# A change to a kernel

A Trainium2 kernel in raw Bass. Each change is traced through the code before it is run; then its result is given, and at the end why.

## The inputs

From the reference program:

~~~python
kernel_name = 'mk_vit_tower_cls_d1_tok_img1024_r4_911b40'
~~~

The reference program's inputs, by name, type and shape:

~~~text
x: float32 [32, 3, 256, 256]
cls_tok: float32 [1, 1, 256]
L0_tok_scharr: float32 [2, 1, 3, 3]
L0_attn_W1: float32 [256, 1024]
L0_attn_b1: float32 [1024]
L0_attn_W2: float32 [256, 256]
L0_attn_b2: float32 [256]
L0_attn_gamma: float32 [256]
L0_attn_beta: float32 [256]
L0_ffn_r1_w: float32 [128, 262]
L0_ffn_r1_b: float32 [128]
L0_ffn_r2_w: float32 [32, 128]
L0_ffn_w_up: float32 [32, 1024, 256]
L0_ffn_w_down: float32 [32, 256, 512]
L0_ffn_a_up: float32 [16, 256, 256]
L0_ffn_a_down: float32 [16, 256, 128]
~~~

## The kernel

This version passes the check below. Parts that the changes do not touch are left out, as marked.

~~~python
from contextlib import ExitStack
import numpy as np
import concourse.bass as bass
from concourse import mybir
P = 128
C3 = 3
D = 256
R = 256
S = R + 1
H = 16
DH = D // H
NE = 32
HID = 128
NST = 8
INTER = 512
# ... lines 16 to 22 stand in the diff
OOB = 1 << 20
CI = 0
CSH = CI + 128
CMK = CSH + 192
CMV = CMK + 256
CBE = CMV + 512
CLE = CBE + 128
CIE = CLE + 128
CSB = CIE + 32
# ... lines 32 to 44 stand in the diff
    c = np.zeros((P, NC_), np.float32)
    p = np.arange(P)
    c[:, CI:CI + 128] = np.eye(128)
    for dy in range(3):
# ... lines 49 to 61 left out
    c[:, CIE:CIE + 32] = np.arange(32) - 64
    c[:, CSB] = e * SLOTS - 1 - OOB
    jn = nb // 4
    for t in range(nb):
        c[t, CTK + t // jn] = 1
        c[t, CTJ + t % jn] = 1
# ... lines 68 to 85 stand in the diff
    f32, f32r, bf16, i32 = mybir.dt.float32, mybir.dt.float32r, mybir.dt.bfloat16, mybir.dt.int32
    ALU, ACT, AX = mybir.AluOpType, mybir.ActivationFunctionType, mybir.AxisListType
    NT = 2 * NB
    NTOK = NB * S
    JN = NB // 4
    CH = JN * S
    ctx = ExitStack()
    with ctx:
        names = set()
        def sb(name, shape, dt=f32):
            return ctx.enter_context(nc.sbuf_tensor(name, shape, dt))
        def sem(name):
            assert name not in names
            names.add(name)
# ... lines 100 to 106 stand in the diff
        ident = cst[:, CI:CI + 128]
        stats8 = sb("stats8", [P, 2, NST])
        n05 = sb("n05", [P, 6])
        r1b_c = sb("r1b_c", [P, 1])
        r2w_sb = sb("r2w_sb", [P, NE])
        slot_token = sb("slot_token", [P, 3 * NE], i32)
        pre_cls = sb("pre_cls", [P, P])
        ph1 = ExitStack()
        def s1(name, shape, dt=f32):
            return ph1.enter_context(nc.sbuf_tensor(name, shape, dt))
# ... lines 117 to 139 left out
        spare = s1("spare", [1, 1])
        sq = s1("sq", [P, 2, 2])
        ps_s = [ctx.enter_context(nc.psum_tensor(f"ps_s{i}", [P, 2, 2, D], f32)) for i in range(2)]
        ps_av = [ctx.enter_context(nc.psum_tensor(f"ps_av{i}", [P, 512], f32)) for i in range(2)]
        ps_f = [ctx.enter_context(nc.psum_tensor(f"ps_f{i}", [P, 512], f32)) for i in range(2)]
        def wait(eng, s, value):
            if isinstance(value, int) and value <= 0:
                return
            eng.wait_ge(s, value)
        def mm3(o, lhs, rhs, first, last):
            lh, ll = lhs
            rh, rl = rhs
            nc.tensor.matmul(o, lh, rh, start=first, stop=False)
            nc.tensor.matmul(o, ll, rh, start=False, stop=False)
            return nc.tensor.matmul(o, lh, rl, start=False, stop=last)
# ... lines 155 to 172 left out
        fill = staging.enter_context(nc.sbuf_tensor("fill", [P, 3, ROW], f32))
        loaded, r1s_loaded, filled = sem("loaded"), sem("r1s_loaded"), sem("filled")
        su_dve, su_act, su_pool, su_pe = sem("su_dve"), sem("su_act"), sem("su_pool"), sem("su_pe")
        with nc.Block() as block:
            loads = [
                (cst[:, :], consts), (w1f, w1.rearrange("(k p) n -> p k n", p=P)), (w2f, w2.rearrange("(k p) n -> p k n", p=P)),
                (r1f, r1w.rearrange("(k p) n -> p k n", p=P)), (tapf, taps), (gbf, gb), (b2f, b2), (clsf, cls_rows),
                (b1uv_sb[:, :], b1uv), (b1qk_sb[:, :], b1qk), (r1b_c[:, :], r1b), (r2w_sb[:, :], r2w),
            ]
            @block.sync
            def _(sp):
# ... lines 184 to 190 stand in the diff
                sp.dma_start(r1st[0:6, :], r1s).then_inc(r1s_loaded, 16)
                sp.wait_ge(r1s_loaded, 16)
            @block.gpsimd
            def _(pool):
# ... lines 195 to 209 left out
            def _(dve):
                tally = [0]
                def link(ins):
                    tally[0] += 1
                    ins.then_inc(su_dve, 1)
                    dve.wait_ge(su_dve, tally[0])
                dve.wait_ge(loaded, 16 * len(loads))
# ... lines 217 to 223 stand in the diff
                link(nc.vector.tensor_scalar(clsn, clsf, mv["z"][:, 0, 0:1], rs["z"][:, 0:1], ALU.subtract, ALU.mult))
                for kt in range(2):
                    nc.vector.tensor_scalar(betaf[:, kt, :], ident, 0.0, gbf[:, 2 + kt:3 + kt], ALU.mult, ALU.add)
                    last = nc.vector.tensor_scalar(w2g[:, kt, :], w2f[:, kt, :], gbf[:, kt:kt + 1], None, ALU.mult)
# ... lines 228 to 296 left out
            def _(act):
# ... lines 298 to 304 left out
                nc.scalar.activation(sccf[0:32, :], ps_av[1][0:32, 0:16], ACT.Silu).then_inc(su_act, 1)
# ... lines 306 to 333 left out
        xf = s1("xf", [P, 2, D])
# ... lines 335 to 337 left out
        x_loaded, gray_a, gray_sum, gray_hi, gray_split = (sem(n) for n in ("x_loaded", "gray_a", "gray_sum", "gray_hi", "gray_split"))
        halo_loaded, conv_done, abs_done, h0_done, h0b_done = (sem(n) for n in ("halo_loaded", "conv_done", "abs_done", "h0_done", "h0b_done"))
        stat_a, ve_a, rs_a, xn_done, xt_ps, xt_hi, xt_done = (sem(n) for n in ("stat_a", "ve_a", "rs_a", "xn_done", "xt_ps", "xt_hi", "xt_done"))
        qk_ps, qk_act, qk_hi, qk_lo, stacked, uv_ps, uv_sum, uv_act = (sem(n) for n in ("qk_ps", "qk_act", "qk_hi", "qk_lo", "stacked", "uv_ps", "uv_sum", "uv_act"))
        cls_ps, cls_act, cls_hi, cls_ready, scores, attn, av_ps, av_out = (sem(n) for n in ("cls_ps", "cls_act", "cls_hi", "cls_ready", "scores", "attn", "av_ps", "av_out"))
        va_done, va_sum, crow_done, crow_out, avt_ps, y_done = (sem(n) for n in ("va_done", "va_sum", "crow_done", "crow_out", "avt_ps", "y_done"))
        stat_z, ve_z, rs_z, z_done, zt_ps, zt_hi, zt_done, w2_ps, h2_done, h2_out = (sem(n) for n in ("stat_z", "ve_z", "rs_z", "z_done", "zt_ps", "zt_hi", "zt_done", "w2_ps", "h2_done", "h2_out"))
        stat_h, ve_h, rs_h, xf_done, xf_out, axf_done = (sem(n) for n in ("stat_h", "ve_h", "rs_h", "xf_done", "xf_out", "axf_done"))
# ... lines 346 to 388 left out
        def _(pe):
# ... lines 390 to 408 left out
            def proj_qk(n, m, kind, unit):
# ... lines 410 to 412 left out
                for a in range(2):
                    col = 512 + 256 * kind + 128 * a
# ... lines 415 to 471 left out
            def body(n, r):
# ... lines 473 to 551 left out
        def _(act):
            def body(n, r):
# ... lines 554 to 594 left out
                if has(gm):
                    act.wait_ge(x_loaded, 32 * (gm + 1))
                    wait(act, gray_split, gm)
                    nc.scalar.activation(g[:, :, :], xb[:, :, 0, :], ACT.Copy,
                                         scale=float(np.float32(GRAY[0]) / 2)).then_inc(gray_a, 1)
# ... lines 600 to 631 left out
        def _(dve):
# ... lines 633 to 651 left out
            def body(n, r):
# ... lines 653 to 748 left out
                if has(d):
                    dve.wait_ge(rs_h, d + 1)
                    wait(dve, xft_ps, d)
                    wait(dve, xf_out, 32 * d)
# ... lines 753 to 758 left out
                    nc.vector.tensor_scalar(sq[:, :, 0:1], mv["x"][:, :, 1:2], float(D) / (D - 1), None, ALU.mult).then_inc(mean_sq, 1)
# ... lines 760 to 763 left out
                if has(c):
                    av_read(2)
                    wait(dve, crow_out, 16 * c)
                    nc.vector.tensor_copy(crow[0:1, :], ps_av[0][0:1, 256:512]).then_inc(crow_done, 1)
# ... lines 768 to 773 left out
                if has(d):
# ... lines 775 to 780 left out
                    nc.vector.tensor_scalar(stats8[:, :, 4:5], sq[:, :, 1:2], float(D) ** 0.5, None, ALU.mult).then_inc(st_done, 1)
            steps(dve, body)
        @block.gpsimd
        def _(pool):
# ... lines 785 to 787 left out
            def body(n, r):
                a, b, c, d, e = n + 2, n + 1, n, n - 1, n - 2
                if has(d):
                    wait(pool, z_done, d)
                    rsqrt("z", ve_z, rs_z, d)
                if has(c):
                    pool.wait_ge(va_done, c + 1)
                    wait(pool, av_ps, av_count(c - 1, 2))
                    nc.gpsimd.tensor_tensor(va2[:, :], va[:, 0, :], va[:, 1, :], ALU.add).then_inc(va_sum, 1)
                if has(b):
                    for kind in range(2):
                        pool.wait_ge(qk_hi, 2 * b + kind + 1)
                        nc.gpsimd.tensor_tensor(qkl[:, 2 * kind:2 * kind + 2, :], qk[:, 2 * kind:2 * kind + 2, :],
                                                qkh[:, 2 * kind:2 * kind + 2, :].bitcast(f32), ALU.subtract).then_inc(qk_lo, 1)
                if has(a):
                    wait(pool, xn_done, a)
                    rsqrt("a", ve_a, rs_a, a)
                    pool.wait_ge(h0_done, a + 1)
                    wait(pool, h2_done, a - 3)
                    nc.gpsimd.tensor_tensor(h0b[(r + 2) % 4][:, :, :], h0[:, :, :],
                                            bias2[:, :].unsqueeze(1).to_broadcast([P, 2, D]), ALU.add).then_inc(h0b_done, 1)
                if has(d):
                    wait(pool, xf_done, d)
                    rsqrt("h", ve_h, rs_h, d)
                    pool.wait_ge(var_sq, d + 1)
                    nc.gpsimd.tensor_tensor(sq[:, :, :], sq[:, :, :], n05[:, 2:6].rearrange("p (a b) -> p a b", a=2),
                                            ALU.pow).then_inc(sq_root, 1)
            steps(pool, body)
        @block.sync
        def _(sp):
# ... lines 818 to 822 left out
            def body(n, r):
                a, b, c, d, e, gm = n + 2, n + 1, n, n - 1, n - 2, n + 3
                if isinstance(n, int) and n == -3:
                    load_x(0)
                nx = n + 4
                if has(nx) and (not isinstance(nx, int) or nx > 0):
                    load_x(nx)
                if has(b):
                    for kind, (dst, slots) in enumerate(((qs, "hhl"), (ks, "hlh"))):
                        sp.wait_ge(qk_hi, 2 * b + kind + 1)
                        sp.wait_ge(qk_lo, 2 * b + kind + 1)
                        for a2 in range(2):
                            for s, part in enumerate(slots):
                                row = 48 * a2 + 16 * s
                                o = dst[(r + 1) % 2]
                                o = o[row:row + 16, :, :] if kind == 0 else o[row:row + 16, a2, :, :]
                                sp.dma_start(o.bitcast(f32), (qkh if part == "h" else qkl)[:, 2 * kind + a2, :].bitcast(f32)).then_inc(stacked, 16)
                if has(gm):
                    wait(sp, conv_done, 2 * gm)
                    sp.wait_ge(gray_split, gm + 1)
                    for out_ap, in_ap in (
                        (halo[1:66, 0:8:2, 1:257], ghl[0:65, :, :]),
                        (halo[0:65, 1:8:2, 1:257], ghl[63:128, :, :]),
                        (halo[65:66, 1:8:4, 1:257], ghl[0:1, 1:4:2, :]),
                        (halo[0:1, 2:8:4, 1:257], ghl[127:128, 0:4:2, :]),
                    ):
                        sp.dma_start(out_ap.bitcast(f32), in_ap.bitcast(f32)).then_inc(halo_loaded, 16)
                if has(d):
                    sp.wait_ge(h2_done, d + 1)
                    for hf in range(2):
# ... lines 853 to 859 stand in the diff
                if has(c):
                    sp.wait_ge(crow_done, c + 1)
                    sp.dma_start(cls_av[bass.ds(c, 1), :], crow[0:1, :]).then_inc(crow_out, 16)
            steps(sp, body)
            sp.wait_ge(h2_out, 32 * NB)
            sp.wait_ge(xf_out, 32 * NB)
# ... lines 866 to 870 left out
            def link(ins, value=None):
                tally[0] += 1
                assert value is None or value == tally[0], (value, tally[0])
                ins.then_inc(s, 1)
                eng.wait_ge(s, tally[0])
            link.tally = tally
            return link
        TI = 2 * JN
        NQ = NT + 1
        hid = [at_all[:, 0:2].rearrange("p i a k q -> p (i a k q)"), at_all[:, 2:4].rearrange("p i a k q -> p (i a k q)"),
               h0b_all[:, :, :, :].rearrange("p i a q -> p (i a q)"), uv_all[:, :, :, :].rearrange("p i a q -> p (i a q)")]
        hid_load = [sem(f"hid_load{c}") for c in range(4)]
        hid_act = sem("hid_act")
        def tiles(k, n):
            return ps_s[k][:, :, :, :].rearrange("p a k q -> p (a k q)")[:, 0:n * NE].rearrange("p (t e) -> p t e", e=NE)
        classes = ExitStack()
        block = classes.enter_context(nc.Block())
# ... lines 888 to 893 stand in the diff
            sp.dma_start(y[B, 0, :], cls_av).then_inc(cls_load, 16)
            sp.dma_start(h0[:, 1, :], cls_rows).then_inc(cls_load, 16)
            for c in range(4):
                sp.dma_start(hid[c][:, 0:TI * P].rearrange("p (m t) -> p m t", t=R),
                             pre_dram[c * JN:(c + 1) * JN].rearrange("m p t -> p m t")).then_inc(hid_load[c], 16)
# ... lines 899 to 905 stand in the diff
            link = chain(dve, ct_dve)
            nc.vector.memset(z[:, 0, :], 0.0)
            nc.vector.memset(xf[:, 0, :], 0.0)
# ... lines 909 to 949 left out
        def _(pool):
            pool.wait_ge(ct_dve, 5)
            nc.gpsimd.tensor_tensor(rs["z"][B, 0:1], ve["z"][B, 0:1], n05[B, 0:1], ALU.pow).then_inc(ct_pool, 1)
            pool.wait_ge(ct_dve, VH_)
            nc.gpsimd.tensor_scalar(ve["h"][B, 0:1], mv["h"][B, 0, 1:2], LN_EPS, None, ALU.add).then_inc(cls_var, 1)
            pool.wait_ge(cls_var, 1)
            nc.gpsimd.tensor_tensor(rs["h"][B, 0:1], ve["h"][B, 0:1], n05[B, 0:1], ALU.pow).then_inc(ct_pool, 1)
            pool.wait_ge(ct_dve, SQ_)
            nc.gpsimd.tensor_tensor(sq[B, 0, :], sq[B, 0, :], n05[B, 2:4], ALU.pow).then_inc(ct_pool, 1)
        @block.scalar
        def _(act):
            def gelu(c):
                act.wait_ge(hid_load[c], 16)
                nc.scalar.activation(hid[c][:, 0:TI * P], hid[c][:, 0:TI * P], ACT.Gelu, bias=r1b_c[:, 0:1]).then_inc(hid_act, 1)
# ... lines 964 to 966 left out
            nc.scalar.activation(axf[B, 0, :], xf[B, 0, :], ACT.Abs).then_inc(ct_act, 1)
# ... lines 968 to 972 left out
        def _(pe):
# ... lines 974 to 993 left out
            nc.tensor.transpose(ps_av[0][0:NST, 0:128], stats8[:, 0, :], ident).then_inc(ct_pe, 1)
# ... lines 995 to 998 left out
            nc.tensor.matmul(ps_f[1][:, 256:384], r1st[:, :], stt[:, 0:128], start=False, stop=True).then_inc(ct_pe, 1)
# ... lines 1000 to 1004 left out
        WAU = 2 * 2 * INTER
        WDN = WAU + 2 * 2 * AINTER
        WCOL = WDN + 5 * D
# ... lines 1008 to 1010 left out
        up_load = [sem("up_load0"), sem("up_load1")]
        down_load = [sem("down_load0"), sem("down_load1")]
        router = ExitStack()
        def s2(name, shape, dt=f32):
            return router.enter_context(nc.sbuf_tensor(name, shape, dt))
        prob = s2("prob", [P, NQ, NE])
        work = s2("work", [P, NQ, NE])
        first = s2("first", [P, NQ, NE])
# ... lines 1019 to 1031 left out
        at_hi = [s2(f"at_hi{k}", [P, NQ, 3 * NE], bf16) for k in range(2)]
        hi_t = [s2(f"hi_t{k}", [P, NQ, 3 * NE], bf16) for k in range(2)]
        by_expert = s2("by_expert", [P, 4 * CH])
        HW = NQ * 3 * NE // 2
        hi_p = [by_expert[:, k * HW:k * HW + HW].bitcast(bf16).rearrange("p (q h) -> p q h", q=NQ) for k in range(2)]
        vacant = s2("vacant", [P, 3 * NE])
        source = s2("source", [P, 3 * NE])
        meta = s2("meta", [P, NQ, ROW - D])
# ... lines 1040 to 1063 left out
        rt_act, rt_pe, rt_dve, rt_pool, sign_done, signs, meta_out = (sem(n) for n in ("rt_act", "rt_pe", "rt_dve", "rt_pool", "sign_done", "signs", "meta_out"))
# ... lines 1065 to 1076 left out
        @block.sync
        def _(sp):
            for m in range(2):
                sp.dma_start(raw[m][:, 0:WDN], wexp[m, :, 0:WDN]).then_inc(up_load[m], 16)
# ... lines 1081 to 1089 stand in the diff
            nc.scalar.activation(prob[:, :, :], work[:, :, :], ACT.Exp).then_inc(rt_act, 1)
            def sign(b):
                act.wait_ge(rt_dve, b * PER + D_SEA)
                nc.scalar.activation(sgn[:, :], score_e[:, SCV:CH], ACT.Sign, bias=cand[:, 0:1].bitcast(f32), scale=-1.0).then_inc(sign_done, 1)
                act.wait_ge(sign_done, b + 1)
                nc.scalar.activation(above[:, SCV:CH], sgn[:, :], ACT.Sign, bias=halves[:, 0:1], scale=-1.0,
                                     accum_out=cnt_act[:, 0:1]).then_inc(signs, 1)
            sign(0)
            with act.Fori(0, (BITS - 1) // BODY) as i:
                for k in range(BODY):
# ... lines 1100 to 1106 stand in the diff
            for i in range(TI):
                last = nc.tensor.transpose(banks[i // 4][:, 128 * (i % 4):128 * (i % 4) + 128],
                                           score_t[:, 4 * i:4 * i + 4, :].rearrange("p c e -> p (c e)"), ident)
            last.then_inc(rt_pe, 1)
            pe.wait_ge(rt_dve, D_SE)
            nc.tensor.matmul(ps_s[0][:, 0, 0, 0:JN], clsk[0:32, :], cst[0:32, CTJ:CTJ + JN], start=True, stop=True).then_inc(rt_pe, 1)
            def total(b):
# ... lines 1114 to 1116 left out
                nc.tensor.matmul(ps_s[1][:, 0, 0, 0:1], cst[:, CBH:CBH + 128], cnt_act[:, 0:1], start=False, stop=True).then_inc(rt_pe, 1)
# ... lines 1118 to 1123 left out
            nc.tensor.matmul(ps_s[1][:, 0, 0, 1:2], cst[:, CLE:CLE + 128], cnt[:, 2:3], start=True, stop=True).then_inc(rt_pe, 1)
            pe.wait_ge(rt_dve, D_SEL)
            nc.tensor.matmul(ps_s[1][:, 0, 0, 2:3], cst[:, CLE:CLE + 128], cnt[:, 3:4], start=True, stop=True).then_inc(rt_pe, 1)
# ... lines 1127 to 1131 left out
            nc.tensor.matmul(ps_av[0][0:NB, 0:NE], clsk[:, 0:NB], cst[:, CBE:CBE + NE], start=True, stop=True).then_inc(rt_pe, 1)
            for k in range(2):
                pe.wait_ge(rt_dve, D_HOT + 2 * k + 2)
                for half, (rhs, ready, count) in enumerate(((hi_p[k], rt_act, 2 + k), (hi_t[k], rt_pool, k + 1))):
                    pe.wait_ge(ready, count)
# ... lines 1137 to 1141 left out
        def _(dve):
# ... lines 1143 to 1156 left out
            dve.wait_ge(rt_act, 1)
# ... lines 1158 to 1167 left out
            link(nc.vector.tensor_tensor(work[:, :, :], score_t[:, :, :], wide(v2), ALU.is_equal))
            link(nc.vector.tensor_tensor(work[:, :, :], work[:, :, :], iota_m, ALU.mult))
            link(nc.vector.tensor_reduce(e1m[:, :], work[:, :, :], AX.X, ALU.min))
            link(nc.vector.tensor_tensor(second[:, :, :], iota_m, wide(e1m), ALU.is_equal))
            link(nc.vector.tensor_tensor(work[:, :, :], first[:, :, :], second[:, :, :], ALU.add))
            nc.vector.tensor_tensor(den[:, :], v1[:, :], v2[:, :], ALU.add)
# ... lines 1174 to 1180 stand in the diff
            link(nc.vector.tensor_tensor(clsk[0:32, :].rearrange("p (c e) -> p c e", c=4),
                                         score_t[0:32, NT, :].unsqueeze(1).to_broadcast([32, 4, NE]),
                                         cst[0:32, CTK:CTK + 4].unsqueeze(2).to_broadcast([32, 4, NE]), ALU.mult), D_SE)
            dve.wait_ge(rt_pe, P_SE)
            se = score_e[:, :].rearrange("p (j s) -> p j s", s=S)
            for b in range((TI + 3) // 4):
# ... lines 1187 to 1251 left out
            link(last, D_HOT)
            for k in range(2):
                link(nc.vector.tensor_tensor(at_hi[k][:, :, :], cst[:, CIO:CIO + 3 * NE].unsqueeze(1).to_broadcast([P, NQ, 3 * NE]),
                                             slot_hi[k][:, :].unsqueeze(2).to_broadcast([P, NQ, 3 * NE]), ALU.is_equal))
# ... lines 1256 to 1263 stand in the diff
        @block.gpsimd
        def _(pool):
            for k in range(2):
                pool.wait_ge(rt_dve, D_HOT + 2 * k + 1)
                nc.gpsimd.tensor_tensor(hi_t[k][:, :, :], at_hi[k][:, :, :],
                                        cst[:, CTN:CTN + NQ].unsqueeze(2).to_broadcast([P, NQ, 3 * NE]), ALU.mult).then_inc(rt_pool, 1)
        block_stack.close()
        router.close()
        CW = CAP + CAP % 2
        slot_tiles = [(s0, min(P, CW - s0)) for s0 in range(0, CW, P)]
        ST = len(slot_tiles)
        experts = ExitStack()
        def s3(name, shape, dt=f32):
            return experts.enter_context(nc.sbuf_tensor(name, shape, dt))
        whi = [s3(f"whi{i}", [P, WCOL], f32r) for i in range(2)]
        wlo = [s3(f"wlo{i}", [P, WCOL], f32r) for i in range(2)]
        xe = [s3(f"xe{i}", [P, ST, ROW]) for i in range(2)]
        xet = [s3(f"xet{i}", [P, 2, 2, CW], f32r) for i in range(2)]
        hs = [s3(f"hs{i}", [P, 2, 5, CW], f32r) for i in range(2)]
        sg = [s3(f"sg{i}", [P, CW]) for i in range(2)]
        hm = [s3(f"hm{i}", [P, CW]) for i in range(2)]
        ye = [s3(f"ye{i}", [P, ST, D]) for i in range(2)]
# ... lines 1286 to 1299 stand in the diff
        dn_piece = [(WDN + 640 * i, WDN + 640 * i + 640) for i in range(DNP)]
        def there(m):
            return not isinstance(m, int) or 0 <= m < NE
        def expert_steps(eng, body):
            for n in range(-1, 4):
                body(n, n % 2)
            with eng.Fori(0, (NE - 8) // 2) as i:
                for k in range(2):
                    body(i * 2 + (4 + k), k)
            for n in range(NE - 4, NE + 1):
                body(n, n % 2)
        block_stack = ExitStack()
        block = block_stack.enter_context(nc.Block())
        def load_count(m, r, per):
            return (m // 2 + 1) * per if isinstance(m, int) else (m + (2 - r)) * (per // 2)
        @block.sync
        def _(sp):
            def load_up(m, r):
                if there(m):
                    wait(sp, w_lo_up, UPP * (m - 1))
                    sp.dma_start(raw[r][:, 0:WDN], wexp[bass.ds(m, 1), :, 0:WDN].rearrange("o p w -> (o p) w")).then_inc(up_load[r], 16)
            def load_down(m, r):
                if there(m):
                    wait(sp, w_lo_dn, DNP * (m - 1))
                    sp.dma_start(raw[r][:, WDN:WCOL], wexp[bass.ds(m, 1), :, WDN:WCOL].rearrange("o p w -> (o p) w")).then_inc(down_load[r], 16)
            def body(n, r):
                if not isinstance(n, int) or n >= 0:
                    load_down(n + 1, 1 - r)
                load_up(n + 3, 1 - r)
            expert_steps(sp, body)
        @block.tensor
        def _(pe):
            def up(n, r, j):
                if j == 0:
                    pe.wait_ge(w_hi_up, UPP * (n + 1))
                    pe.wait_ge(w_lo_up, UPP * (n + 1))
                    pe.wait_ge(xet_done, n + 1)
                b = (5 * r + j) % 2
                wait(pe, h_done, 5 * n + j - 1)
                for part in range(2):
                    for kt in range(2):
                        if j < 4:
                            col = kt * 1024 + part * INTER + j * 128
                        else:
                            col = WAU + kt * 2 * AINTER + part * AINTER
                        last = mm3(ps_s[b][:, part, :, :].rearrange("p k q -> p (k q)")[:, 0:CW],
# ... lines 1346 to 1379 stand in the diff
        def _(act):
            def gate(n, r, j):
                act.wait_ge(up_ps, 5 * n + j + 1)
                wait(act, h_done, 5 * n + j - 1)
                b = (5 * r + j) % 2
                nc.scalar.activation(sg[b][:, :], ps_s[b][:, 0, :, :].rearrange("p k q -> p (k q)")[:, 0:CW], ACT.Silu).then_inc(gate_act, 1)
            def hidden_hi(n, r, j):
                act.wait_ge(h_done, 5 * n + j + 1)
                wait(act, down_ps, ST * (n - 1))
                nc.scalar.activation(hs[r][:, 0, j, :], hm[(5 * r + j) % 2][:, :], ACT.Copy).then_inc(h_hi, 1)
            def split_up(m, r, k):
                if not there(m):
                    return
                if k == 0:
                    act.wait_ge(up_load[r], load_count(m, r, 16))
                    wait(act, up_ps, 5 * (m - 1))
                lo, hi = up_piece[k]
                nc.scalar.activation(whi[r][:, lo:hi], raw[r][:, lo:hi], ACT.Copy).then_inc(w_hi_up, 1)
            def split_down(m, r, k):
                if not there(m):
                    return
                if k == 0:
                    act.wait_ge(down_load[r], load_count(m, r, 16))
                    wait(act, down_ps, ST * (m - 1))
                lo, hi = dn_piece[k]
                nc.scalar.activation(whi[r][:, lo:hi], raw[r][:, lo:hi], ACT.Copy).then_inc(w_hi_dn, 1)
            def weigh(m, r, st):
                if not there(m):
                    return
                if st == 0:
                    act.wait_ge(w_ready, m + 1)
                    wait(act, added, 16 * ST * (m - 1))
                w = slot_tiles[st][1]
# ... lines 1413 to 1448 stand in the diff
            def hidden(n, r, j):
                b = (5 * r + j) % 2
                dve.wait_ge(gate_act, 5 * n + j + 1)
                wait(dve, down_ps, ST * (n - 1))
                o = ps_s[b][:, 1, :, :].rearrange("p k q -> p (k q)")[:, 0:CW]
                wait(dve, h_lo, 5 * n + j - 1)
                if j < 4:
                    nc.vector.tensor_tensor(hm[b][:, :], o, sg[b][:, :], ALU.mult).then_inc(h_done, 1)
                else:
                    nc.vector.scalar_tensor_tensor(hm[b][:, :], o, 0.05, sg[b][:, :], ALU.mult, ALU.mult).then_inc(h_done, 1)
                dve.wait_ge(h_hi, 5 * n + j + 1)
                nc.vector.tensor_tensor(hs[r][:, 1, j, :], hm[b][:, :], hs[r][:, 0, j, :].bitcast(f32), ALU.subtract).then_inc(h_lo, 1)
            def split_lo(piece, done, ready, count, r):
                lo, hi = piece
                dve.wait_ge(ready, count)
                nc.vector.tensor_tensor(wlo[r][:, lo:hi], raw[r][:, lo:hi], whi[r][:, lo:hi].bitcast(f32), ALU.subtract).then_inc(done, 1)
            def row_weight(m, r):
                dve.wait_ge(xe_load[r], load_count(m, r, 16 * ST))
                wait(dve, ye_done, ST * (m - 1))
                mine = cst[:, CIO + m:CIO + m + 1] if isinstance(m, int) else cst[:, bass.ds(m + CIO, 1)]
                nc.vector.scalar_tensor_tensor(is0[r][:, :], xe[r][:, :, D + 2], mine, xe[r][:, :, D], ALU.is_equal, ALU.mult)
# ... lines 1470 to 1539 stand in the diff
        raw_stack.close()
def layouts(x, cls_tok, scharr, W1, b1, W2, b2, gamma, beta, r1_w, r1_b, r2_w, w_up, w_down, a_up, a_down):
    def by_lane(t):
# ... lines 1543 to 1561 left out
def kernel(x, cls_tok, L0_tok_scharr, L0_attn_W1, L0_attn_b1, L0_attn_W2, L0_attn_b2, L0_attn_gamma, L0_attn_beta,
# ... lines 1563 to 1568 left out
    nb = laid["x"].shape[0]
# ... lines 1570 to 1578 left out
~~~

## The check

Each version is built for the chip and then run in the instruction-level simulator with its race detector on. The run must end, and the outputs must be finite and agree with the reference within bounds. A version can fail by a data race, a semaphore race, a deadlock, NaN or inf, wrong values, a read of memory that it has not written, or a refusal by the build. The simulator fills memory that was never written with NaN and refuses most reads of bytes that still belong to an earlier tile.

## Change 1, to the kernel above

~~~diff
--- before.py
+++ after.py
@@ -16,7 +16,7 @@
 AINTER = 128
 NG = 16
 SLOTS = 384
-ROW = 260
+ROW = 259
 LN_EPS = 1e-5
 GRAY = (0.2989, 0.587, 0.114)
 CAP_FACTOR = 1.25
@@ -32,13 +32,11 @@
 CTK = CSB + 1
 CTJ = CTK + 4
 CTM = CTJ + 8
-CTI = CTM + 32
-CFI = CTI + 65
-CEM = CFI + 3
+CEM = CTM + 32
 CIO = CEM + 96
 CTN = CIO + 128
 CP1 = CTN + 65
-CBH = CP1 + 1
+CBH = CP1 + 2
 CRS = CBH + 128
 NC_ = CRS + 1
 def constants(nb):
@@ -68,18 +66,15 @@
         c[(t // jn) * 32:(t // jn) * 32 + 32, CTM + t] = 1
     for t in range(2 * nb):
         q = (t % (2 * jn)) * 4 + t // (2 * jn)
-        c[:, CTI + q] = (t // 2) * S + 1 + (t % 2) * 128 + p
-        c[:, CTN + q] = t
-    c[:nb, CTI + 2 * nb] = np.arange(nb) * S
-    c[:, CTN + 2 * nb] = 2 * nb
-    c[:, CEM:CEM + 96] = ((2 * nb + 1) * P + 1 + p)[:, None] + np.tile(np.arange(3) * P, NE)[None, :]
+        c[:, CTN + q] = t // 2 + 1
+    c[:, CTN + 2 * nb] = p + 1
+    c[:, CEM:CEM + 96] = (nb * S + S + p)[:, None] + np.tile(np.arange(3) * P, NE)[None, :]
     c[:, CIO:CIO + 128] = np.arange(128)
     c[:, CP1] = p + 1
+    c[:, CP1 + 1] = p + 129
     c[:, CBH:CBH + 128] = 0.5 * c[:, CBE:CBE + 128]
     c[:, CRS] = 1
     c[5, CRS] = 1.0 / D
-    for st in range(3):
-        c[:, CFI + st] = nb * S + st * P + p
     return c
 def build(nc, x, cls_rows, w1, b1uv, b1qk, w2, b2, gb, taps, r1w, r1s, r1b, r2w, wexp, consts, out,
           NB=32, CAP=321):
@@ -100,7 +95,7 @@
             return ctx.enter_context(nc.semaphore(name))
         def dram(name, shape, dt=f32):
             return nc.dram_tensor(name, shape, dt, kind="Internal").ap()
-        token_rows = dram("token_rows", [(NT + 1) * P + SLOTS, ROW])
+        token_rows = dram("token_rows", [NTOK + SLOTS, ROW])
         pre_dram = dram("pre_dram", [NB, P, R])
         cls_av = dram("cls_av", [NB, D])
         cst = sb("cst", [P, NC_])
@@ -184,7 +179,7 @@
                 for o, i in loads:
                     sp.dma_start(o, i).then_inc(loaded, 16)
                 sp.wait_ge(su_dve, 3)
-                sp.dma_start(token_rows[(NT + 1) * P:(NT + 1) * P + SLOTS, :].rearrange("(n p) w -> p n w", p=P), fill[:, :, :]).then_inc(filled, 16)
+                sp.dma_start(token_rows[NTOK:NTOK + SLOTS, :].rearrange("(n p) w -> p n w", p=P), fill[:, :, :]).then_inc(filled, 16)
                 sp.dma_start(out[NTOK:NTOK + SLOTS, :].rearrange("(n p) w -> p n w", p=P), fill[:, :, 0:D]).then_inc(filled, 16)
                 sp.wait_ge(filled, 32)
                 sp.wait_ge(su_pool, 1)
@@ -217,7 +212,6 @@
                 nc.vector.memset(fill[:, :, :], 0.0)
                 link(nc.vector.bn_stats(bn["z"][:, 0, :], clsf))
                 link(nc.vector.bn_aggr(mv["z"][:, 0, :], bn["z"][:, 0, :]))
-                nc.vector.tensor_copy(fill[:, :, ROW - 1].bitcast(i32), cst[:, CFI:CFI + 3])
                 link(nc.vector.tensor_scalar(ve["z"][:, 0:1], mv["z"][:, 0, 1:2], LN_EPS, None, ALU.add))
                 link(nc.vector.tensor_copy(w1s[:, 0, :, :], w1f))
                 dve.wait_ge(su_pool, 3)
@@ -853,7 +847,7 @@
                         sp.dma_start(out[bass.ds(d * S + 1 + 128 * hf, 128), :], h2[:, hf, :]).then_inc(h2_out, 16)
                     sp.wait_ge(xf_done, d + 1)
                     for hf in range(2):
-                        sp.dma_start(token_rows[bass.ds(2 * d * P + hf * P, P), 0:D], xf[:, hf, :]).then_inc(xf_out, 16)
+                        sp.dma_start(token_rows[bass.ds(d * S + 1 + 128 * hf, 128), 0:D], xf[:, hf, :]).then_inc(xf_out, 16)
                 if has(e):
                     sp.wait_ge(pre_done, e + 1)
                     sp.dma_start(pre_dram[bass.ds(e, 1), :, :].rearrange("o p t -> (o p) t"), pre[:, :]).then_inc(pre_out, 16)
@@ -888,6 +882,7 @@
         cls_load, ct_dve, ct_pe, ct_pool, ct_act, cls_var, cls_out = (sem(n) for n in ("cls_load", "ct_dve", "ct_pe", "ct_pool", "ct_act", "cls_var", "cls_out"))
         B = slice(0, NB)
         clsr = h0[:, 0, :]
+        by_image = token_rows[0:NTOK, :].rearrange("(b s) w -> b s w", s=S)
         Z_, ZT_, VH_, XF_, SQ_, ST_, XT_, PRE_ = 6, 8, 11, 12, 16, 19, 21, 22
         @block.sync
         def _(sp):
@@ -899,7 +894,7 @@
             sp.wait_ge(ct_dve, VH_)
             sp.dma_start(out[0:NTOK, :].rearrange("(b s) w -> b s w", s=S)[:, 0, :], h2[B, 0, :]).then_inc(cls_out, 16)
             sp.wait_ge(ct_dve, XF_)
-            sp.dma_start(token_rows[NT * P:NT * P + P, 0:D], xf[:, 0, :]).then_inc(cls_out, 16)
+            sp.dma_start(by_image[:, 0, 0:D], xf[B, 0, :]).then_inc(cls_out, 16)
             sp.wait_ge(cls_out, 32)
         @block.vector
         def _(dve):
@@ -1081,9 +1076,11 @@
             sp.dma_start(raw[0][:, WDN:WCOL], wexp[0, :, WDN:WCOL]).then_inc(down_load[0], 16)
             sp.wait_ge(rt_dve, D_SCO)
             for c in range(4):
-                sp.dma_start(token_rows[c * TI * P:(c + 1) * TI * P, D:ROW].rearrange("(i p) w -> p i w", p=P), meta[:, c:NT:4, :]).then_inc(meta_out, 16)
-            sp.dma_start(token_rows[NT * P:NQ * P, D:ROW], meta[:, NT, :]).then_inc(meta_out, 16)
-            sp.wait_ge(meta_out, 80)
+                for hf in range(2):
+                    sp.dma_start(by_image[c * JN:(c + 1) * JN, 1 + 128 * hf:129 + 128 * hf, D:ROW].rearrange("b p w -> p b w"),
+                                 meta[:, 4 * hf + c:NT:8, :]).then_inc(meta_out, 16)
+            sp.dma_start(by_image[:, 0, D:ROW], meta[B, NT, :]).then_inc(meta_out, 16)
+            sp.wait_ge(meta_out, 144)
         @block.scalar
         def _(act):
             act.wait_ge(rt_dve, D_LOG)
@@ -1100,7 +1097,10 @@
                     sign(i * BODY + (1 + k))
             for k in range(2):
                 act.wait_ge(rt_dve, D_HOT + 2 * k + 1)
-                nc.scalar.activation(hi_p[k][:, :, :], at_hi[k][:, :, :], ACT.Copy, scale=cst[:, CP1:CP1 + 1]).then_inc(rt_act, 1)
+                for hf in range(2):
+                    halves_of = [t[:, 0:NT, :].rearrange("p (j f c) h -> p f j (c h)", f=2, c=4)[:, hf] for t in (hi_p[k], at_hi[k])]
+                    nc.scalar.activation(halves_of[0], halves_of[1], ACT.Copy, scale=cst[:, CP1 + hf:CP1 + hf + 1])
+                nc.scalar.activation(hi_p[k][:, NT, :], at_hi[k][:, NT, :], ACT.Copy, scale=0.0).then_inc(rt_act, 1)
         @block.tensor
         def _(pe):
             pe.wait_ge(rt_dve, D_SCO)
@@ -1174,7 +1174,6 @@
             link(nc.vector.tensor_tensor(prob[:, :, :], prob[:, :, :], work[:, :, :], ALU.mult))
             nc.vector.reciprocal(top[:, :], den[:, :])
             link(nc.vector.scalar_tensor_tensor(flat(score_t), flat(work), -1.0, flat(prob), ALU.add, ALU.add))
-            nc.vector.tensor_copy(meta[:, :, 3].bitcast(i32), cst[:, CTI:CTI + NQ])
             nc.vector.tensor_tensor(meta[:, :, 0], v1[:, :], top[:, :], ALU.mult)
             nc.vector.tensor_tensor(meta[:, :, 1], v2[:, :], top[:, :], ALU.mult)
             link(nc.vector.tensor_scalar(meta[:, :, 2], e0m[:, :], 64.0, None, ALU.add), D_SCO)
@@ -1256,8 +1255,8 @@
                 link(nc.vector.tensor_tensor(at_lo[k][:, :, :], cst[:, CIO:CIO + P].unsqueeze(1).to_broadcast([P, NQ, P]),
                                              slot_lo[k][:, :].unsqueeze(2).to_broadcast([P, NQ, P]), ALU.is_equal))
             dve.wait_ge(rt_pe, P_INV)
-            nc.vector.tensor_scalar(vacant[:, :], ps_f[0][:, 0:3 * NE], 0.0, None, ALU.is_equal)
-            link(nc.vector.tensor_scalar(source[:, :], ps_f[1][:, 0:3 * NE], float(P), -1.0, ALU.mult, ALU.add))
+            nc.vector.tensor_scalar(vacant[:, :], ps_f[1][:, 0:3 * NE], 0.0, None, ALU.is_equal)
+            link(nc.vector.tensor_scalar(source[:, :], ps_f[1][:, 0:3 * NE], float(S), -float(S), ALU.mult, ALU.add))
             nc.vector.tensor_tensor(vacant[:, :], vacant[:, :], cst[:, CEM:CEM + 3 * NE], ALU.mult)
             link(nc.vector.tensor_tensor(source[:, :], source[:, :], ps_f[0][:, 0:3 * NE], ALU.add))
             link(nc.vector.tensor_tensor(slot_token[:, :], source[:, :], vacant[:, :], ALU.add))
@@ -1286,14 +1285,10 @@
         weight = [s3(f"weight{i}", [P, ST]) for i in range(2)]
         is0 = [s3(f"is0{i}", [P, ST]) for i in range(2)]
         wd = [s3(f"wd{i}", [P, ST]) for i in range(2)]
-        which = [s3(f"which{i}", [P, ST], i32) for i in range(2)]
-        tok = [s3(f"tok{i}", [P, ST], i32) for i in range(2)]
-        spare = s3("spare_pool", [1, 1])
         xe_load = [sem("xe_load0"), sem("xe_load1")]
         w_hi_up, w_hi_dn, w_lo_up, w_lo_dn, xet_ps, xet_hi, xet_done = (sem(n) for n in ("w_hi_up", "w_hi_dn", "w_lo_up", "w_lo_dn", "xet_ps", "xet_hi", "xet_done"))
         up_ps, gate_act, h_done, h_hi, h_lo, down_ps, ye_done = (sem(n) for n in ("up_ps", "gate_act", "h_done", "h_hi", "h_lo", "down_ps", "ye_done"))
-        w_part, w_ready, tok_ready, added = (sem(n) for n in ("w_part", "w_ready", "tok_ready", "added"))
-        carried, which_ready = sem("carried"), sem("which_ready")
+        w_part, w_ready, added, tail_clear = (sem(n) for n in ("w_part", "w_ready", "added", "tail_clear"))
         UPP, DNP = 4, 2
         WPC = WDN // UPP
         up_piece = [(WPC * i, WPC * i + WPC) for i in range(UPP)]
@@ -1346,34 +1341,43 @@
                                    (whi[r][:, col:col + 128], wlo[r][:, col:col + 128]),
                                    (xet[r][:, 0, kt, :], xet[r][:, 1, kt, :]), kt == 0, kt == 1)
                 last.then_inc(up_ps, 1)
-            def down(m, r):
-                pe.wait_ge(h_hi, 5 * m + 5)
-                pe.wait_ge(h_lo, 5 * m + 5)
-                pe.wait_ge(w_hi_dn, DNP * (m + 1))
-                pe.wait_ge(w_lo_dn, DNP * (m + 1))
-                for st, (s0, w) in enumerate(slot_tiles):
-                    wait(pe, ye_done, ST * m + st - 1)
-                    for j in range(5):
-                        col = WDN + j * D
-                        last = mm3(ps_av[(ST * r + st) % 2][0:w, 0:D], (hs[r][:, 0, j, s0:s0 + w], hs[r][:, 1, j, s0:s0 + w]),
-                                   (whi[r][:, col:col + D], wlo[r][:, col:col + D]), j == 0, j == 4)
-                    last.then_inc(down_ps, 1)
+            def down(m, r, st):
+                if not there(m):
+                    return
+                if st == 0:
+                    pe.wait_ge(h_hi, 5 * m + 5)
+                    pe.wait_ge(h_lo, 5 * m + 5)
+                    pe.wait_ge(w_hi_dn, DNP * (m + 1))
+                    pe.wait_ge(w_lo_dn, DNP * (m + 1))
+                s0, w = slot_tiles[st]
+                wait(pe, ye_done, ST * m + st - 1)
+                for j in range(5):
+                    col = WDN + j * D
+                    last = mm3(ps_av[(ST * r + st) % 2][0:w, 0:D], (hs[r][:, 0, j, s0:s0 + w], hs[r][:, 1, j, s0:s0 + w]),
+                               (whi[r][:, col:col + D], wlo[r][:, col:col + D]), j == 0, j == 4)
+                last.then_inc(down_ps, 1)
+            def turn(m, r):
+                if not there(m):
+                    return
+                pe.wait_ge(xe_load[r], load_count(m, r, 16 * ST))
+                wait(pe, xet_done, m)
+                for kt in range(2):
+                    for st, (s0, w) in enumerate(slot_tiles):
+                        last = nc.tensor.transpose(ps_f[kt][:, s0:s0 + w], xe[r][0:w, st, kt * 128:kt * 128 + 128], ident[0:w, 0:w])
+                last.then_inc(xet_ps, 1)
             def body(n, r):
                 if there(n):
                     up(n, r, 0)
                     up(n, r, 1)
-                if there(n + 1):
-                    pe.wait_ge(xe_load[1 - r], load_count(n + 1, 1 - r, 16 * ST))
-                    wait(pe, xet_done, n + 1)
-                    for kt in range(2):
-                        for st, (s0, w) in enumerate(slot_tiles):
-                            last = nc.tensor.transpose(ps_f[kt][:, s0:s0 + w], xe[1 - r][0:w, st, kt * 128:kt * 128 + 128], ident[0:w, 0:w])
-                    last.then_inc(xet_ps, 1)
-                if there(n - 1):
-                    down(n - 1, 1 - r)
+                down(n - 1, 1 - r, 0)
                 if there(n):
                     up(n, r, 2)
+                down(n - 1, 1 - r, 1)
+                turn(n + 1, 1 - r)
+                if there(n):
                     up(n, r, 3)
+                down(n - 1, 1 - r, 2)
+                if there(n):
                     up(n, r, 4)
             expert_steps(pe, body)
         @block.scalar
@@ -1413,36 +1417,39 @@
                 act.wait_ge(down_ps, ST * m + st + 1)
                 nc.scalar.activation(ye[r][0:w, st, :], ps_av[(ST * r + st) % 2][0:w, 0:D], ACT.Copy,
                                      scale=weight[r][0:w, st:st + 1]).then_inc(ye_done, 1)
-            def rows_of(m, r):
-                first = 3 * m if isinstance(m, int) else bass.ds(3 * m, ST)
-                places = slot_token[:, first:first + ST] if isinstance(m, int) else slot_token[:, first]
-                nc.scalar.activation(which[r][:, :], places, ACT.Copy).then_inc(which_ready, 1)
+            def turned_hi(m, r):
+                if not there(m):
+                    return
+                act.wait_ge(xet_ps, m + 1)
+                wait(act, up_ps, 5 * (m - 1))
+                for kt in range(2):
+                    last = nc.scalar.activation(xet[r][:, 0, kt, :], ps_f[kt][:, 0:CW], ACT.Copy)
+                last.then_inc(xet_hi, 1)
             def body(n, r):
-                if isinstance(n, int) and n == -1:
-                    rows_of(0, 0)
-                    rows_of(1, 1)
                 if there(n):
-                    for j in range(2):
-                        gate(n, r, j)
-                        hidden_hi(n, r, j)
+                    gate(n, r, 0)
+                    hidden_hi(n, r, 0)
+                    gate(n, r, 1)
+                    hidden_hi(n, r, 1)
+                split_down(n, r, 0)
+                split_down(n, r, 1)
+                weigh(n - 1, 1 - r, 0)
+                if there(n):
+                    gate(n, r, 2)
+                    hidden_hi(n, r, 2)
                 split_up(n + 1, 1 - r, 0)
+                weigh(n - 1, 1 - r, 1)
+                turned_hi(n + 1, 1 - r)
                 split_up(n + 1, 1 - r, 1)
-                weigh(n - 1, 1 - r, 0)
+                if there(n):
+                    gate(n, r, 3)
+                    hidden_hi(n, r, 3)
+                weigh(n - 1, 1 - r, 2)
                 split_up(n + 1, 1 - r, 2)
                 split_up(n + 1, 1 - r, 3)
-                weigh(n - 1, 1 - r, 1)
-                split_down(n, r, 0)
-                weigh(n - 1, 1 - r, 2)
-                split_down(n, r, 1)
                 if there(n):
-                    for j in range(2, 5):
-                        gate(n, r, j)
-                        hidden_hi(n, r, j)
-                    wait(act, added, 16 * ST * (n - 1))
-                    act.wait_ge(xe_load[r], load_count(n, r, 16 * ST))
-                    nc.scalar.activation(tok[r][:, :], xe[r][:, :, D + 3].bitcast(i32), ACT.Copy).then_inc(tok_ready, 1)
-                if there(n + 2) and (not isinstance(n, int) or n >= 0):
-                    rows_of(n + 2, r)
+                    gate(n, r, 4)
+                    hidden_hi(n, r, 4)
             expert_steps(act, body)
         @block.vector
         def _(dve):
@@ -1470,70 +1477,64 @@
                 nc.vector.scalar_tensor_tensor(wd[r][:, :], xe[r][:, :, D + 2], mine, xe[r][:, :, D + 1], ALU.not_equal, ALU.mult).then_inc(w_part, 1)
                 dve.wait_ge(w_part, m + 1)
                 nc.vector.tensor_tensor(weight[r][:, :], is0[r][:, :], wd[r][:, :], ALU.add).then_inc(w_ready, 1)
+            def turned_lo(m, r):
+                if not there(m):
+                    return
+                dve.wait_ge(xet_hi, m + 1)
+                for kt in range(2):
+                    last = nc.vector.tensor_tensor(xet[r][:, 1, kt, :], ps_f[kt][:, 0:CW], xet[r][:, 0, kt, :].bitcast(f32), ALU.subtract)
+                last.then_inc(xet_done, 1)
+            def up_lo(m, r, k):
+                if there(m):
+                    split_lo(up_piece[k], w_lo_up, w_hi_up, UPP * m + k + 1, r)
             def body(n, r):
                 if there(n):
                     hidden(n, r, 0)
                     hidden(n, r, 1)
-                if there(n + 1):
-                    dve.wait_ge(xet_ps, n + 2)
-                    for kt in range(2):
-                        last = nc.vector.tensor_copy(xet[1 - r][:, 0, kt, :], ps_f[kt][:, 0:CW])
-                    last.then_inc(xet_hi, 1)
-                    dve.wait_ge(xet_hi, n + 2)
-                    for kt in range(2):
-                        last = nc.vector.tensor_tensor(xet[1 - r][:, 1, kt, :], ps_f[kt][:, 0:CW], xet[1 - r][:, 0, kt, :].bitcast(f32), ALU.subtract)
-                    last.then_inc(xet_done, 1)
-                    for k in range(UPP):
-                        split_lo(up_piece[k], w_lo_up, w_hi_up, UPP * (n + 1) + k + 1, 1 - r)
-                if there(n):
                     for k in range(DNP):
                         split_lo(dn_piece[k], w_lo_dn, w_hi_dn, DNP * n + k + 1, r)
+                    hidden(n, r, 2)
+                up_lo(n + 1, 1 - r, 0)
+                turned_lo(n + 1, 1 - r)
+                up_lo(n + 1, 1 - r, 1)
+                if there(n):
+                    hidden(n, r, 3)
                 if there(n + 1):
                     row_weight(n + 1, 1 - r)
+                up_lo(n + 1, 1 - r, 2)
+                up_lo(n + 1, 1 - r, 3)
                 if there(n):
-                    hidden(n, r, 2)
-                    hidden(n, r, 3)
                     hidden(n, r, 4)
             expert_steps(dve, body)
         @block.gpsimd
         def _(pool):
             last_row = pool.to_reg(NTOK + SLOTS - 1)
-            last_token = pool.to_reg(NQ * P + SLOTS - 1)
-            def carry(count):
-                wait(pool, carried, count)
-                nc.gpsimd.tensor_tensor(spare[:, :], ident[0:1, 0:1], ident[0:1, 0:1], ALU.add).then_inc(carried, 1)
-            def adds_before(n):
-                return max(0, n) if isinstance(n, int) else n
-            def gathers_before(n):
-                return min(NE, n + 2) if isinstance(n, int) else n + 2
-            def gather(m, r):
-                pool.wait_ge(which_ready, m + 1)
+            def gather(m):
+                if not there(m):
+                    return
+                r = m % 2
                 wait(pool, xet_ps, m - 1)
                 wait(pool, w_ready, m - 1)
-                wait(pool, tok_ready, m - 1)
-                carry(m if isinstance(m, int) and m < 2 else m + ST * adds_before(m - 2))
-                for st in range(ST):
+                for st, (s0, w) in enumerate(slot_tiles):
                     nc.gpsimd.indirect_dma_start(
-                        out=xe[r][:, st, :], out_offset=None, in_=token_rows,
-                        in_offset=bass.IndirectOffsetOnAxis(ap=which[r][:, st:st + 1], axis=0),
-                        bounds_check=last_token, oob_is_err=True).then_inc(xe_load[r], 16)
-            def body(n, r):
-                if isinstance(n, int) and n == -1:
-                    gather(0, 0)
-                    gather(1, 1)
-                if there(n - 1):
-                    pool.wait_ge(tok_ready, n)
-                    wait(pool, added, 16 * ST * (n - 1))
-                    for st, (s0, w) in enumerate(slot_tiles):
-                        pool.wait_ge(ye_done, ST * (n - 1) + st + 1)
-                        carry(ST * (n - 1) + st + gathers_before(n))
-                        nc.gpsimd.indirect_dma_start(
-                            out=out, out_offset=bass.IndirectOffsetOnAxis(ap=tok[1 - r][0:w, st:st + 1], axis=0),
-                            in_=ye[1 - r][0:w, st, :], in_offset=None, bounds_check=last_row, oob_is_err=True,
-                            compute_op=ALU.add).then_inc(added, 16)
-                if there(n + 2) and (not isinstance(n, int) or n >= 0):
-                    gather(n + 2, r)
-            expert_steps(pool, body)
+                        out=xe[r][0:w, st, :], out_offset=None, in_=token_rows,
+                        in_offset=bass.IndirectOffsetOnAxis(ap=slot_token[0:w, 3 * m + st:3 * m + st + 1], axis=0),
+                        bounds_check=last_row, oob_is_err=True).then_inc(xe_load[r], 16)
+            for i in range(2):
+                last = nc.gpsimd.memset(xe[i][64:P, ST - 1, :], 0.0)
+            last.then_inc(tail_clear, 1)
+            pool.wait_ge(tail_clear, 1)
+            gather(0)
+            gather(1)
+            for m in range(NE):
+                gather(m + 2)
+                wait(pool, added, 16 * ST * m)
+                for st, (s0, w) in enumerate(slot_tiles):
+                    pool.wait_ge(ye_done, ST * m + st + 1)
+                    nc.gpsimd.indirect_dma_start(
+                        out=out, out_offset=bass.IndirectOffsetOnAxis(ap=slot_token[0:w, 3 * m + st:3 * m + st + 1], axis=0),
+                        in_=ye[m % 2][0:w, st, :], in_offset=None, bounds_check=last_row, oob_is_err=True,
+                        compute_op=ALU.add).then_inc(added, 16)
             pool.wait_ge(added, 16 * ST * NE)
         block_stack.close()
         experts.close()
~~~

### Trace

1. Hunks in order.
- `ROW` 260 to 259; `CTI`, `CFI` dropped, `CP1` two columns; `CTN`, `CEM` take new values.
- `token_rows` becomes [NTOK + SLOTS, ROW], in the row order of `out`; fill, `xf`, class and `meta` stores re-addressed, partly through `by_image`; `meta_out` 80 to 144.
- The `fill[:, :, ROW - 1]` and `meta[:, :, 3]` copies go.
- `hi_p[k]` is written by three activations; `vacant` reads `ps_f[1]`; `source` scaled by S.
- `which`, `tok`, `spare`, `tok_ready`, `carried`, `which_ready` go; `tail_clear` is added.
- PE, ACT and DVE bodies reordered; the hi copy of `xet` moves to ACT.
- Pool loop unrolled, offsets from `slot_token`, gathers on `[0:w]`, memset of the `xe` tail.

2. Sizes. NB = 32, S = 257, NTOK = 8224, NT = 64, NQ = 65, JN = 8, CW = 322, `slot_tiles` = (0,128), (128,128), (256,66), ST = 3. SBUF use shrinks. Rows of 259 fp32 stay element aligned.

3. `meta` stores. q = (t % 16)·4 + t // 16, and t = 16c + 2j + hf gives q = 8j + 4hf + c. The slice `4 * hf + c:NT:8` picks j = 0..7, matching images `c * JN` onward, rows 1 + 128hf + p. Eight DMAs plus the class one give 9 × 16 = 144, equal to the wait. Every row of each image gets columns 0:256 and 256:259; the fill covers rows 8224..8607.

4. Index arithmetic. `(j f c)` with f = 2, c = 4 is the same q. `hi_p` carries p + 1 (hf 0) or p + 129 (hf 1), at most 256, exact in bf16; class tile 0. `hi_t` carries image + 1, and p + 1 for the class tile. `source` = 257·(image + 1) − 257 + position = image·257 + 1 + 128hf + p, the row of `out`. A vacant slot has `ps_f[1]` = 0, `source` = −257, plus `CEM` = 8224 + 257 + p + 128·st, giving 8224 + p + 128·st, at most 8607 = `last_row`. Indices within one scatter stay unique. The matmuls that fill `ps_f` here are left out.

5. `rt_act` on the third activation only. The three writes are disjoint, and the Trainium skill, page PSUM — Partial Sum Buffer, states that the ScalarE queue is strict FIFO and that an attached increment fires on completion. `scale=0.0` on finite one-hot data gives 0. The count stays 2 + k.

6. Tail of `xe`. `row_weight` reads all 128 partitions of `xe[r][:, :, D..D+2]`; gathers write 0:66 of tile 2; the memset covers 64:128, and `pool.wait_ge(tail_clear, 1)` precedes `gather(0)`. The reader waits on `xe_load`, which follows. All bytes are written.

7. Deadlock in PE, ACT, DVE, trip n. PE `down(n-1, 0)` needs `h_lo` 5n from the previous trip and `w_lo_dn` 2n, also previous. `down(n-1, 1)` needs `ye_done` 3(n−1), the third weigh of expert n−2. `down(n-1, 2)` needs `ye_done` 3(n−1)+1, from `weigh(n-1, 0)`, which ACT issues before gate 2. `turned_hi(n+1)` needs `xet_ps` n+2, posted by `turn` before `up(n, r, 3)`. `split_down(n, r, 0)` waits `down_ps` 3(n−1), posted in trip n−1. No cycle among these.

8. Deadlock with Pool. At m, `gather(m + 2)` waits `xet_ps` m+1 and `w_ready` m+1: posted in trip m−1. For m = 0 these come from trip −1, where `row_weight(0)` needs only `xe_load[0]` ≥ 48. `turn(m+2)` in trip m+1 needs that gather, issued after the scatters of m−1, which need `ye_done` 3m from trip m. `weigh(m, 0)` waits `added` 48(m−1), scatters up to m−2, issued earlier. At m = 30, 31 the gather returns at once; the final 1536 = 48·32 is reached.

9. PSUM banks `ps_f`. ACT reads after `xet_ps`, DVE after `xet_hi`, the next `turn(m)` after `xet_done` ≥ m. The three engines are serial. `xet[r]` hi overwrite waits `up_ps` 5(m−1), the end of expert m−2's ups; the lo write follows through `xet_hi`.

10. Overwrite of `xe[r]` by `gather(m)`: readers of m−2 are `turn` (`xet_ps` m−1) and `row_weight` (`w_ready` m−1, behind `w_part`). The `tok` reader is gone. Closed.

11. `xe_load[r]` counts: can gather(m+2) increments meet the wait for gather m? It waits `xet_ps` ≥ m+1 and `w_ready` ≥ m+1, so both waiters on 48(m//2+1) have passed. For m = 0: waiters at 48, `gather(2)` after both. Ordered.

12. `added`: Pool waits 48m before issuing the scatters of m, so increments past 48m start only once all earlier ones have landed. ACT waits 48(m−1) at `weigh(m, 0)`. Are the increments of scatter m−1, which carry the count past 48(m−1), ordered with that wait? Scatter (m−1, 0) waits `ye_done` 3(m−1)+1, from trip m, while ACT's wait lies in trip m+1; the ACT wait is not before them. The value still has one meaning: Pool's own wait at 48(m−1) precedes those DMAs, so 48(m−1) is met only by scatters up to m−2. The old code held the same pair of waits, `wait(act, added, 16 * ST * (m - 1))` and the Pool barrier, and here the barrier line closes it.

13. `ye[r]` overwrite by `weigh(m)` follows scatter m−2 by step 12. `weight[r]` overwrite by `row_weight(m)` waits `ye_done` 3(m−1); for m = n+1 that is `weigh(n-1, 2)`, issued after `hidden_hi(n, 3)`, which needs only the `h_done` of `hidden(n, r, 3)`. No cycle. `is0`, `wd` overwrite: same engine, behind later waits on DVE-derived counts; `gather(m)` had waited `w_ready` m−1 and `row_weight(m)` waits on its `xe_load`.

14. `hm`, `sg`, `hs`: `hidden_hi(n)` waits `down_ps` 3(n−1), readers of expert n−2, unchanged. `whi[r]` up pieces: overwrite waits `up_ps` 5(m−1); the DVE reader `split_lo` of m−2 preceded those ups through `w_lo_up`. Down pieces: `down_ps` 3(m−1) likewise. `raw` loads wait on `w_lo_up`, `w_lo_dn` as before.

15. Removed `carry`. It brought a compute instruction before each indirect DMA, with the semaphore `carried`. `slot_token` is written in the router block, before `block_stack.close()`, and is only read now. With static addresses in an unrolled loop no data dependency rested on `carry`. Descriptor load: the Pool queue holds at most a gather group and a scatter group between waits; the Trainium skill does not say a limit that this meets.

16. Operands. ACT Copy from PSUM into float32r `xet` has the same output form as `hidden_hi` into `hs`, a 4-byte SBUF output from a legal PSUM reader. The memset starts at partition 64 over 64 partitions in SBUF, legal for GpSimd. The `hi_p` view has two free dims: 8 × 384 with step 768.

17. Weighing. No race, cycle or unwritten read follows from the printed lines. The riskiest new access is `row_weight` reading partitions 66:128 of `xe`, closed by the memset and `pool.wait_ge(tail_clear, 1)`; next is the loss of `carry`. The forecast is a pass.

Verdict before the run: it passes the check (chance of passing: 66 in 100).

### Result

The version passed the check. It also gave the right result on a Trainium2 chip.

## Why change 1 passed

A near version read memory that it had not written, or went out of bounds:

~~~text
RuntimeError: Attempt to read data for sbuf tensor xe0 (id: 131) accessed memory that's potentially conflicting with
  - at_lo1 (line 1010, 
~~~

From that version to this one:

~~~diff
--- before.py
+++ after.py
@@ -1289,5 +1289,5 @@
         w_hi_up, w_hi_dn, w_lo_up, w_lo_dn, xet_ps, xet_hi, xet_done = (sem(n) for n in ("w_hi_up", "w_hi_dn", "w_lo_up", "w_lo_dn", "xet_ps", "xet_hi", "xet_done"))
         up_ps, gate_act, h_done, h_hi, h_lo, down_ps, ye_done = (sem(n) for n in ("up_ps", "gate_act", "h_done", "h_hi", "h_lo", "down_ps", "ye_done"))
-        w_part, w_ready, added = (sem(n) for n in ("w_part", "w_ready", "added"))
+        w_part, w_ready, added, tail_clear = (sem(n) for n in ("w_part", "w_ready", "added", "tail_clear"))
         UPP, DNP = 4, 2
         WPC = WDN // UPP
@@ -1521,4 +1521,8 @@
                         in_offset=bass.IndirectOffsetOnAxis(ap=slot_token[0:w, 3 * m + st:3 * m + st + 1], axis=0),
                         bounds_check=last_row, oob_is_err=True).then_inc(xe_load[r], 16)
+            for i in range(2):
+                last = nc.gpsimd.memset(xe[i][64:P, ST - 1, :], 0.0)
+            last.then_inc(tail_clear, 1)
+            pool.wait_ge(tail_clear, 1)
             gather(0)
             gather(1)
~~~

The weak spot is the third slot tile of `xe`. CW = 322 gives widths 128, 128 and 66, and the gathers now write `xe[r][0:w, st, :]`, so no DMA fills partitions 66 to 127 of tile 2. `row_weight` still reads all 128 partitions through `xe[r][:, :, D + 2]`, `D` and `D + 1`. Before the change, the gathers filled every partition.

`nc.gpsimd.memset(xe[i][64:P, ST - 1, :], 0.0)` writes those bytes in both buffers. `pool.wait_ge(tail_clear, 1)` puts it before `gather(0)`, which orders the overlap on partitions 64 and 65. `row_weight` waits on `xe_load`, which those gathers raise, so it comes after the memset.

The near version lacks these lines. Its message names `xe0` in conflict with `at_lo1`, a routing tile whose space `xe0` likely took after `router.close()`. The message does not name the reader. The printed readers of `xe` are `turn`, which reads only `0:w`, and `row_weight`, so `row_weight` is the one that reaches the unwritten tail.

The rule comes from the message and the check: for most reads, a tensor's bytes must be written under its own name before they are read. `weigh` uses only `weight[r][0:w, ...]`, so the stale rows would likely not reach `out` on a chip; that is not run.

The trace in hindsight. Step 6 decided it; step 17 ranked it first.

False steps, none affecting the verdict:
- Step 8, "needs only `xe_load[0]`": `row_weight(0)` also waits `w_part` 1, its own, and DVE reaches it only after the waits on `w_hi_up` and `xet_hi` in `up_lo` and `turned_lo`.
- Step 13, "needs only the `h_done`": `hidden_hi` also waits `down_ps` 3(n−1).
- Step 15, "before each indirect DMA": `carry` ran once per three gathers, once per scatter.
- Step 15, "at most a gather group and a scatter group": `gather(0)` and `gather(1)` issue six DMAs with no wait between.

Step 4 rested on left-out matmuls and routing for the `ps_f` roles and unique indices. Step 5 took queue order as completion order. The result confirms the index arithmetic and shows that dropping `carry` caused no failure in these runs.

To carry over. When a load is narrowed to the rows in use, as `[0:w]` here, list every reader of that buffer and check whether one still spans all partitions. Most such readers must be narrowed too, or need the tail written under the buffer's name, ordered before the load where the two overlap.
